# A change to a kernel

A Trainium2 kernel in raw Bass. Each change is traced through the code before it is run; then its result is given, and at the end why.

## The kernel

This version passes the check below. Parts that the changes do not touch are left out, as marked.

~~~python
from contextlib import ExitStack
import numpy as np
import concourse.bass as bass
from concourse import mybir
F32 = mybir.dt.float32
F16 = mybir.dt.float16
BF16 = mybir.dt.bfloat16
I32 = mybir.dt.int32
ALU = mybir.AluOpType
ACT = mybir.ActivationFunctionType
AX = mybir.AxisListType
P = 128
B, T = 2, 1024
NT = T // P
DEPTH, HEADS, DH, WIN = 6, 16, 64, 32
# ... lines 16 to 33 left out
def rope_tables():
# ... lines 35 to 41 left out
    scale = (base[None, :] ** power[:, None]).astype(np.float32)
    scale = np.concatenate([scale, scale], -1)
    sign = np.where(np.arange(DH) < DH // 2, -1, 1).astype(np.float32)
    cos, sin = np.cos(freqs), np.sin(freqs) * sign
    inv = (np.float32(1.0) / scale).astype(np.float32)
    four = np.stack([cos * scale * np.float32(QK_SCALE), sin * scale * np.float32(QK_SCALE), cos * inv, sin * inv])
# ... lines 48 to 54 left out
def rsqrt_steps(dve, done, at, v, y, t, least, add, between={}):
# ... lines 56 to 63 left out
    step(dve.tensor_scalar(v, v, add, least, ALU.add, ALU.max))
    step(dve.tensor_scalar(y.bitcast(I32), v.bitcast(I32), 1, None, ALU.logical_shift_right))
    step(dve.tensor_scalar(y.bitcast(I32), y.bitcast(I32), -1.0, RSQRT_SEED, ALU.mult, ALU.add))
    for _ in range(3):
        step(dve.tensor_tensor(t, y, y, ALU.mult))
        step(dve.scalar_tensor_tensor(out=t, in0=t, scalar=-0.5, in1=v, op0=ALU.mult, op1=ALU.mult))
        step(dve.scalar_tensor_tensor(out=y, in0=t, scalar=1.5, in1=y, op0=ALU.add, op1=ALU.mult))
# ... lines 71 to 75 left out
def start_at_one(nc, sems):
    with nc.Block() as block:
        @block.sync
        def _(sp):
            for sem in sems:
                sp.sem_inc(sem, 1)
# ... lines 82 to 84 left out
    def sb(name, shape, dt=F32):
        return ctx.enter_context(nc.sbuf_tensor(name, shape, dt))
# ... lines 87 to 89 left out
    def sem(name):
        if not held:
            ctx.callback(give_back)
        held.append(nc.alloc_semaphore(name=name))
        return held[-1]
# ... lines 95 to 100 left out
        sb, ps, sem = scope(nc, ctx)
# ... lines 102 to 179 left out
def norm_phase(nc, c, name, src, dst, affine=None):
    NGR = B * NG
    with ExitStack() as ctx:
        sb, ps, sem = scope(nc, ctx)
# ... lines 184 to 194 left out
        with nc.Block() as block:
# ... lines 196 to 207 left out
            def _(dve):
# ... lines 209 to 220 left out
                for g in range(NGR):
                    for j in range(4):
                        dve.tensor_scalar(xn[:, g, j, :], tok[g][:, j, :], mv[:, g, j, 0:1],
                                          rstd[:, g * 4 + j:g * 4 + j + 1], ALU.subtract, ALU.mult).then_inc(xn_ready, 1)
            @block.scalar
            def _(act):
                for g, (b, s) in enumerate(place):
                    act.wait_ge(back_ready, g + 1)
                    if affine:
                        gain, offset = (c.cols[:, c.col[x]:c.col[x] + 1] for x in affine)
                        act.activation(dst[:, b, s:s + GT], back[g][:, :], ACT.Identity, bias=offset, scale=gain).then_inc(out_done, 1)
                    else:
                        act.copy(dst[:, b, s:s + GT], back[g][:, :]).then_inc(out_done, 1)
def attention_phase(nc, c, layer, nm):
# ... lines 235 to 257 left out
    with nc.Block() as block:
        @block.gpsimd
        def _(pool):
# ... lines 261 to 267 left out
            def stages(project, turn, attend, finish):
# ... lines 269 to 276 left out
                if turn:
                    b, t, n, later = turn
                    for i in range(2):
                        pool.wait_ge(s.t_ready, 4 * n + 2 * i + 2)
                        part = slice(i * INNER, (i + 1) * INNER)
                        pool.tensor_tensor(t1[:, part], t1[:, part], t2[:, part], ALU.add).then_inc(s.rot_sum, 1)
                    pool.wait_ge(s.newton, NEWTON * (n + 1))
                    for i in range(2):
                        pool.wait_ge(s.rot_sum, 2 * n + i + 1)
                        part = slice(i * INNER, (i + 1) * INNER)
                        pool.tensor_tensor(qview(t1[:, part]), qview(t1[:, part]),
                                           c.rnorm[:, i * HEADS:(i + 1) * HEADS].unsqueeze(2).to_broadcast([P, HEADS, DH]),
                                           ALU.mult).then_inc(s.scaled, 1)
# ... lines 290 to 398 left out
        def _(dve):
            def cosine(i, t, n):
                part = slice(i * INNER, (i + 1) * INNER)
                dve.tensor_tensor(qview(t1[:, part]), qview(qk[:, part]),
                                  c.rl[:, 2 * i, bass.ds(t * DH, DH)].unsqueeze(1).to_broadcast([P, HEADS, DH]),
                                  ALU.mult).then_inc(s.t_ready, 1)
            def sine(i, t, n):
                part = slice(i * INNER, (i + 1) * INNER)
                table = c.rl[:, 2 * i + 1, bass.ds(t * DH, DH)].rearrange("p (a d) -> p a d", a=2)
                dve.tensor_tensor(t2[:, part].rearrange("p (h a d) -> p h a d", a=2, d=DH // 2), swapped(qk[:, part]),
                                  table.unsqueeze(1).to_broadcast([P, HEADS, 2, DH // 2]),
                                  ALU.mult).then_inc(s.t_ready, 1)
            def stages(project, turn, attend, finish):
                if attend:
# ... lines 413 to 418 left out
                    dve.tensor_tensor(pr[:, :, :].rearrange("p (k a) j -> p a k j", a=2),
                                      sc.rearrange("p (a k j) -> p a k j", a=2, j=KEYS),
                                      c.mx[:, :].rearrange("p (a k) -> p a k", a=2).unsqueeze(3).to_broadcast([P, 2, PAIRS, KEYS]),
                                      ALU.subtract).then_inc(s.centred, 1)
                if project:
                    n = project[2]
                    for i in range(2):
                        dve.wait_ge(s.sq_done, 2 * n + i + 1)
                        dve.tensor_reduce(c.ssq[:, i * HEADS:(i + 1) * HEADS], qview(sq[:, i * INNER:(i + 1) * INNER]),
                                          AX.X, ALU.add).then_inc(s.ssq_done, 1)
                if finish:
                    b, t, n, _ = finish
                    dve.wait_ge(s.wo_done, n + 1)
                    dve.tensor_tensor(c.xB[:, b, bass.ds(PAD + t * P, P)], vo[:, 0:P],
                                      c.xA[:, b, bass.ds(PAD + t * P, P)], ALU.add).then_inc(s.x_done, 1)
                def row_sums():
                    if attend:
                        n = attend[2]
                        dve.wait_ge(s.exp_done, n + 1)
                        dve.tensor_reduce(c.rsum[:, :], pr[:, :, :], AX.X, ALU.add).then_inc(s.inverted, 1)
# ... lines 439 to 454 left out
                if attend:
# ... lines 456 to 460 left out
                    dve.tensor_tensor(c.On[:, :, :].rearrange("p (k a) d -> p a k d", a=2),
                                      vo.rearrange("p (a k d) -> p a k d", a=2, d=DH),
                                      c.rsum[:, :].rearrange("p (k a) -> p a k", a=2).unsqueeze(3).to_broadcast([P, 2, PAIRS, DH]),
                                      ALU.mult).then_inc(s.o_normed, 1)
                if project:
                    sine(1, project[1], project[2])
            for i in range(2):
                scale = c.qks[:, i, bass.ds(layer * DH, DH)]
                dve.tensor_tensor(c.rl[:, 2 * i, :].rearrange("p (t d) -> p t d", d=DH), c.rope[:, 2 * i, :, :],
                                  scale.unsqueeze(1).to_broadcast([P, NT, DH]), ALU.mult).then_inc(s.table, 1)
                other = c.qks[:, 2 + i, bass.ds(layer * DH, DH)]
                dve.tensor_tensor(c.rl[:, 2 * i + 1, :].rearrange("p (t d) -> p t d", d=DH), c.rope[:, 2 * i + 1, :, :],
                                  other.unsqueeze(1).to_broadcast([P, NT, DH]), ALU.mult).then_inc(s.table, 1)
# ... lines 474 to 477 left out
        def _(act):
            def stages(project, turn, attend, finish):
# ... lines 480 to 485 left out
                if attend:
                    n = attend[2]
                    act.wait_ge(s.centred, n + 1)
                    act.activation(pr[:, :, :], pr[:, :, :], ACT.Exp).then_inc(s.exp_done, 1)
# ... lines 490 to 524 left out
            act.activation(c.scrap[:, :], c.ones[:, 0:1], ACT.Exp).then_inc(s.table_load, 1)
# ... lines 526 to 535 left out
class TransformerSemaphores:
    def __init__(self, sem, nm):
# ... lines 538 to 559 left out
        self.f_out, self.f_x, self.f_cols, self.f_next = (
            sem(nm + "_f_out"), sem(nm + "_f_x"), sem(nm + "_f_cols"), sem(nm + "_f_next"))
        self.f_load = sem(nm + "_f_load")
def ffn_phase(nc, c, layer, nm):
# ... lines 564 to 568 left out
    with nc.Block() as block:
        @block.tensor
        def _(pe):
# ... lines 572 to 580 left out
            def expand(g, i):
# ... lines 582 to 585 left out
                gate, lin = pairs[q % 2]
                pe.matmul(gate[0:w, :], c.W1[:, FF + at:FF + at + w], c.fxnT[:, g % 2, :], start=True, stop=True).then_inc(s.f_h, 1)
                pe.matmul(lin[0:w, :], c.W1[:, at:at + w], c.fxnT[:, g % 2, :], start=True, stop=True).then_inc(s.f_h, 1)
            def contract(g):
# ... lines 590 to 592 left out
                last.then_inc(s.f_out, 1)
# ... lines 594 to 605 left out
        def _(dve):
# ... lines 607 to 622 left out
            def normalise(g):
                if g >= 2:
                    dve.wait_ge(s.f_turned, group0 + g - 1)
                for j in range(4):
                    n = 4 * g + j
                    dve.tensor_scalar(c.fxn[:, g % 2, j, :], rows[g][:, j * P:(j + 1) * P], c.fmv[:, n, 0:1], c.frstd[:, n:n + 1],
                                      ALU.subtract, ALU.mult).then_inc(s.f_xn, 1)
            def multiply(g, i):
# ... lines 631 to 633 left out
                dve.scalar_tensor_tensor(out=c.fh[0:w, g % 2, i, :], in0=pairs[q % 2][1][0:w, :], scalar=c.lcols[0:w, 3 + i:4 + i],
                                         in1=c.fg[0:w, i, :], op0=ALU.add, op1=ALU.mult).then_inc(s.f_prod, 1)
            def finish(g):
                b, at = place[g]
                dve.wait_ge(s.f_out, group0 + g + 1)
                dve.scalar_tensor_tensor(out=c.xA[:, b, PAD + at:PAD + at + GT], in0=rows[g], scalar=c.lcols[:, 2:3],
                                         in1=c.xB[:, b, PAD + at:PAD + at + GT], op0=ALU.add, op1=ALU.add).then_inc(s.f_x, 1)
# ... lines 641 to 652 left out
        def _(act):
            act.activation(c.scrap[:, :], c.ones[:, 0:1], ACT.Gelu).then_inc(s.f_load, 1)
            act.wait_ge(s.f_cols, layer + 1)
            def scale(g):
                act.wait_ge(s.f_turned, group0 + g + 1)
                if g >= 2:
                    act.wait_ge(s.f_h, 2 * chunk0 + 2 * NC * (g - 1))
                act.activation(c.fxnT[:, g % 2, :], rows[g], ACT.Identity, bias=c.lcols[:, 1:2], scale=c.lcols[:, 0:1]).then_inc(s.f_xnT, 1)
            def gelu(g, i):
                w, q = FFC[i][1], NC * g + i
                act.wait_ge(s.f_h, 2 * chunk0 + 2 * q + 1)
                if g > 0:
                    act.wait_ge(s.f_prod, chunk0 + q - NC + 1)
                act.activation(c.fg[0:w, i, :], pairs[q % 2][0][0:w, :], ACT.Gelu, bias=c.lcols[0:w, 6 + i:7 + i]).then_inc(s.f_gelu, 1)
            scale(0)
            for g in range(NGR):
                gelu(g, 0)
                gelu(g, 1)
                if g + 1 < NGR:
                    scale(g + 1)
                gelu(g, 2)
        @block.sync
        def _(sp):
            nxt = sp.snap((layer + 1) % (TEST.get("depth", DEPTH)))
            sp.dma_start(c.Wqkv[:, :], c.d["L0_ffn_Wqkv"][bass.ds(nxt, 1)].rearrange("l p n -> p (l n)")).then_inc(s.f_next, 16)
            sp.dma_start(c.Wo[:, :, :], c.d["L0_ffn_Wo"][bass.ds(nxt, 1)].rearrange("l (j p) n -> p (l j) n", p=P)).then_inc(s.f_next, 16)
            sp.wait_ge(s.f_next, 32 * (layer + 1))
            settle(sp, c)
def residual_phase(nc, c, name, scale):
    with ExitStack() as ctx:
        _, _, sem = scope(nc, ctx)
        done = sem(name)
        with nc.Block() as block:
            @block.vector
            def _(dve):
                for b in range(B):
                    dve.scalar_tensor_tensor(out=c.X[:, b, PAD:PAD + T], in0=c.xA[:, b, PAD:PAD + T], scalar=scale, in1=c.X[:, b, PAD:PAD + T],
                                             op0=ALU.mult, op1=ALU.add).then_inc(done, 1)
def transformer(nc, c, nm, dump=None):
    norm_phase(nc, c, nm + "n", c.X, c.xA)
    with ExitStack() as ctx:
        sb, ps, sem = scope(nc, ctx)
        c.rl = sb("rl" + nm, [P, 4, NT * DH])
        with ExitStack() as low:
            sb, ps, _ = scope(nc, low)
            c.xq = [sb(f"xq{b}" + nm, [P, P]) for b in range(B)]
            c.xs = [sb(f"xs{b}" + nm, [P, WIN + P]) for b in range(B)]
            c.t1, c.t2, c.sq = (sb(x + nm, [P, 2 * INNER]) for x in ("t1", "t2", "sq"))
            c.ssq, c.rnorm, c.ntmp = (sb(x + nm, [P, 2 * HEADS]) for x in ("ssq", "rnorm", "ntmp"))
            c.mx, c.rsum = (sb(x + nm, [P, HEADS]) for x in ("mx", "rsum"))
            c.QT = sb("QT" + nm, [P, PAIRS, P])
            c.Vw = sb("Vw" + nm, [P, NW, PAIRS * DH])
            c.On = sb("On" + nm, [P, HEADS, DH])
            c.probs = sb("probs" + nm, [P, HEADS, KEYS])
            c.PT, c.OT = (sb(x + nm, [P, PAIRS * P]) for x in ("PT", "OT"))
            c.fxs, c.fxnT = sb("fxs" + nm, [P, B, T]), sb("fxnT" + nm, [P, 2, GT])
            c.fxn = sb("fxn" + nm, [P, 2, 4, P])
            c.fg, c.fh = sb("fg" + nm, [P, 3, GT]), sb("fh" + nm, [P, 2, 3, GT])
            c.fstat, c.fmv = sb("fstat" + nm, [P, B * NT, 6]), sb("fmv" + nm, [P, B * NT, 2])
            c.fvar, c.frstd, c.ftmp = (sb(x + nm, [P, B * NT]) for x in ("fvar", "frstd", "ftmp"))
            c.lcols = sb("lcols" + nm, [P, LV])
            bank = ps("banks" + nm, [P, 8 * 512])
            c.qk_ps, c.vo_ps, c.sc_ps = bank[:, 0:2048], bank[:, 2048:3072], bank[:, 3072:4096]
            part = lambda i: bank[:, i * 512:(i + 1) * 512]
            c.row_ps = [part(i) for i in range(4)]
            c.h_ps = [(part(4), part(5)), (part(6), part(7))]
            c.sems[nm] = TransformerSemaphores(sem, nm)
            with nc.Fori(0, c.depth) as layer:
                attention_phase(nc, c, layer, nm)
                ffn_phase(nc, c, layer, nm)
    residual_phase(nc, c, nm + "res", 0.5)
GATES = ("i", "f", "o", "g")
EARLY_TERMS = [(0, 0), (1, 0), (2, 0), (0, 1), (1, 1)]
LAST_TERM = (0, 2)
MOST = 1e37
def recurrence_phase(nc, c):
    with ExitStack() as ctx:
        sb, ps, sem = scope(nc, ctx)
        Wg = sb("Wgates", [P, 4, 2, P])
        Wparts = sb("Wparts", [P, 3, 3, P], BF16)
        wrest = sb("wrest", [P, 3, P])
        bias = sb("gate_bias", [1, 4, P])
        Weg = sb("Weg", [P, P])
        hbuf = [sb(f"hbuf{i}", [P, B, CH]) for i in range(2)]
# ... lines 737 to 743 stand in the diff
        o_bank = [ps(f"o_bank{i}", [P, 512]) for i in range(2)]
        e_bank = ps("e_bank", [P, 512])
        w_in, zeroed, w_split = sem("r_w_in"), sem("r_zeroed"), sem("r_w_split")
        table_loaded, g_done, s_done, o_done, e_done = (
# ... lines 748 to 758 stand in the diff
                for i, g in enumerate(GATES):
                    sp.dma_start(Wg[:, i, :, :], c.d[f"L0_attn_W{g}"].rearrange("(a p) n -> p a n", p=P)).then_inc(w_in, 16)
                    sp.dma_start(bias[:, i, :], c.d[f"L0_attn_b{g}"].rearrange("(a n) -> a n", a=1)).then_inc(w_in, 16)
                sp.dma_start(Weg[:, :], c.d["L0_attn_Weg"]).then_inc(w_in, 16)
                sp.wait_ge(w_in, 16 * 9)
            @block.gpsimd
            def _(pool):
                pool.memset(cn[:, :, :], 0.0).then_inc(zeroed, 1)
                pool.memset(hbuf[1][:, :, :], 0.0).then_inc(zeroed, 1)
                pool.memset(hparts[:, :, :], 0.0).then_inc(zeroed, 1)
            @block.vector
            def _(dve):
                dve.wait_ge(w_in, 16 * 9)
                W = Wg[:, 0:3, 1, :]
                dve.tensor_copy(Wparts[:, :, 0, :], W).then_inc(w_split, 1)
                dve.wait_ge(w_split, 1)
                dve.tensor_tensor(wrest[:, :, :], W, Wparts[:, :, 0, :], ALU.subtract).then_inc(w_split, 1)
                dve.wait_ge(w_split, 2)
                dve.tensor_copy(Wparts[:, :, 1, :], wrest[:, :, :]).then_inc(w_split, 1)
                dve.wait_ge(w_split, 3)
                dve.tensor_tensor(Wparts[:, :, 2, :], wrest[:, :, :], Wparts[:, :, 1, :], ALU.subtract).then_inc(w_split, 1)
        with nc.Block() as block:
            @block.tensor
            def _(pe):
                def project(j, at, which):
                    gate, part = which // 2, which % 2
                    if GATES[gate] in "go":
                        bank = g_bank if GATES[gate] == "g" else o_bank
                        out = bank[j][:, 0:CH * B].rearrange("p (s b) -> p b s", b=B)
                        first = part == 0
                    else:
                        out = s_bank[j][:, 0:CH * 2 * B].rearrange("p (s g b) -> p g b s", g=2, b=B)[:, gate]
                        first = which == 0
                    if part == 0:
                        lhsT, rhs = bias[0:1, gate, :], c.ones[0:1, 0:B * CH].rearrange("p (b s) -> p b s", b=B)
                    else:
                        lhsT, rhs = Wg[:, gate, 0, :], c.xA[:, :, bass.ds(at, CH)]
                    return pe.matmul(out, lhsT, rhs, start=first, stop=False, skip_group_check=True)
                def recur(out, gate, terms):
                    for w_part, h_part in terms:
                        last = pe.matmul(out, Wparts[:, gate, w_part, :], hparts[:, h_part, :], start=False,
                                         stop=(w_part, h_part) == LAST_TERM, skip_group_check=True)
                    return last
                for which in range(8):
                    project(0, PAD, which)
                with pe.Fori(0, CHUNKS // 2) as it:
                    for j in range(2):
                        for s in range(CH):
                            n = it * (2 * CH) + j * CH + s
                            h = hbuf[j][:, :, s - 1] if s else hbuf[1 - j][:, :, CH - 1]
                            i_out, f_out = (s_bank[j][:, (s * 2 + gate) * B:(s * 2 + gate + 1) * B] for gate in range(2))
                            o_out = o_bank[j][:, s * B:(s + 1) * B]
                            pe.wait_ge(h_ready, n + 1)
# ... lines 812 to 823 stand in the diff
                                project(1 - j, it * (2 * CH) + (PAD + (j + 1) * CH), s // 2)
            @block.scalar
            def _(act):
                act.activation(c.scrap[:, :], c.ones[:, 0:1], ACT.Exp).then_inc(table_loaded, 1)
                with act.Fori(0, CHUNKS // 2) as it:
                    for j in range(2):
                        for s in range(CH):
# ... lines 831 to 841 stand in the diff
            @block.vector
            def _(dve):
                with dve.Fori(0, CHUNKS // 2) as it:
                    for j in range(2):
                        for s in range(CH):
# ... lines 847 to 864 stand in the diff
                            dve.wait_ge(fno_done, n + 1)
# ... lines 866 to 871 stand in the diff
                            dve.reciprocal(rn[:, :], no[:, :]).then_inc(rn_done, 1)
                            dve.wait_ge(c_done, n + 1)
                            dve.wait_ge(rn_done, n + 1)
                            h = hbuf[j][:, :, s]
                            dve.tensor_tensor(h, cn[:, 0, :], rn[:, :], ALU.mult).then_inc(h_ready, 1)
                            dve.tensor_tensor(hparts[:, 0, :], cn[:, 0, :], rn[:, :], ALU.mult).then_inc(h_split, 1)
                            dve.wait_ge(h_ready, n + 1 + 1)
# ... lines 879 to 890 stand in the diff
                    for j in range(2):
                        pool.wait_ge(h_ready, it * (2 * CH) + (j + 1) * CH + 1)
                        at = it * (2 * CH) + (PAD + j * CH)
                        pool.tensor_tensor(c.xB[:, :, bass.ds(at, CH)], hbuf[j][:, :, :], c.xA[:, :, bass.ds(at, CH)],
                                           ALU.add).then_inc(y_done, 1)
def experts_phase(nc, c, nm):
    E, N16 = EXPERTS, B * NT
    EP = E + 8 - TOPK
    with ExitStack() as ctx:
        sb, ps, sem = scope(nc, ctx)
        wg1, wg2, bg1 = sb("wg1" + nm, [P, GH]), sb("wg2" + nm, [GH, 2 * E]), sb("bg1" + nm, [GH, 1])
        bg2, We, be = sb("bg2" + nm, [P, 2 * E]), sb("We" + nm, [P, E, P]), sb("be" + nm, [E, P])
        hT = sb("hT" + nm, [GH, B, T])
        lg, pb, gates = sb("lg" + nm, [P, N16, E]), sb("pb" + nm, [P, N16, EP]), sb("gates" + nm, [P, N16, EP])
        mx, sm = sb("emx" + nm, [P, N16]), sb("esm" + nm, [P, N16])
        top, drop = sb("top" + nm, [P, N16, 8]), sb("drop" + nm, [P, N16, 8])
        gT = sb("gT" + nm, [E, B, T])
        xt = [sb(f"ext{b}" + nm, [P, P]) for b in range(B)]
        y = [[sb(f"ey{b}{i}" + nm, [P, P]) for i in range(2)] for b in range(B)]
        with ExitStack() as low:
            _, ps, sem = scope(nc, low)
            h_ps = [ps(f"eh{i}" + nm, [P, 512]) for i in range(4)]
            l_ps = ps("el" + nm, [P, 512])
            w_in, small_in, h_done, gelu, logits = (sem(nm + x) for x in ("w_in", "small_in", "h_done", "gelu", "logits"))
            soft, exped, topped = (sem(nm + x) for x in ("soft", "exped", "topped"))
            gt_turned, gt_ready, filled, loaded = sem(nm + "gt_turned"), sem(nm + "gt_ready"), sem(nm + "filled"), sem(nm + "loaded")
            with nc.Block() as block:
                @block.sync
                def _(sp):
                    with nc.allow_non_contiguous_dma(reason="a short vector to a column"):
                        sp.dma_start(bg1[:, :], c.d["L1_ffn_bg1"].rearrange("(p a) -> p a", a=1)).then_inc(small_in, 16)
                    sp.dma_start(wg1[:, :], c.d["L1_ffn_wg1"]).then_inc(small_in, 16)
                    sp.dma_start(wg2[:, :], c.d["L1_ffn_wg2"]).then_inc(small_in, 16)
                    sp.dma_start(bg2[:, :], c.d["L1_ffn_bg2"].partition_broadcast(P)).then_inc(small_in, 16)
                    sp.dma_start(be[:, :], c.d["L1_ffn_be"]).then_inc(small_in, 16)
                    sp.dma_start(We[:, :, :], c.d["L1_ffn_We"].rearrange("e p n -> p e n")).then_inc(w_in, 16)
                    sp.wait_ge(w_in, 16)
                    sp.wait_ge(small_in, 16 * 5)
                @block.gpsimd
                def _(pool):
                    pool.memset(pb[:, :, E:EP], -1.0).then_inc(filled, 1)
                    pool.memset(drop[:, :, TOPK:8], -1.0).then_inc(filled, 1)
                @block.tensor
                def _(pe):
                    pe.wait_ge(small_in, 16 * 5)
                    for g in range(4):
                        pe.matmul(h_ps[g][0:GH, :], wg1[:, :], c.xA[:, g // 2, PAD + (g % 2) * GT:PAD + (g % 2 + 1) * GT],
                                  start=True, stop=True).then_inc(h_done, 1)
                    for n in range(N16):
                        if n % 4 == 0:
                            pe.wait_ge(gelu, n // 4 + 1)
                        last = pe.matmul(l_ps[:, n * E:(n + 1) * E], hT[:, n // NT, (n % NT) * P:(n % NT + 1) * P], wg2[:, 0:E],
                                         start=True, stop=True)
                    last.then_inc(logits, 1)
                    for g in range(4):
                        pe.wait_ge(topped, N16 + 1)
                        for j in range(4):
                            last = pe.transpose(h_ps[g][0:E, j * P:(j + 1) * P], gates[:, 4 * g + j, 0:E], c.ident[:, :])
                        last.then_inc(gt_turned, 1)
                @block.scalar
                def _(act):
                    for g in range(4):
                        act.wait_ge(h_done, g + 1)
                        act.activation(hT[:, g // 2, (g % 2) * GT:(g % 2 + 1) * GT], h_ps[g][0:GH, :], ACT.Gelu, bias=bg1[:, :]).then_inc(gelu, 1)
                    act.wait_ge(soft, 3)
                    act.activation(pb[:, :, 0:E], lg[:, :, :], ACT.Exp).then_inc(exped, 1)
                    for g in range(4):
                        act.wait_ge(gt_turned, g + 1)
                        act.copy(gT[:, g // 2, (g % 2) * GT:(g % 2 + 1) * GT], h_ps[g][0:E, :]).then_inc(gt_ready, 1)
                @block.vector
                def _(dve):
                    k = 0
                    def step(instruction):
                        nonlocal k
                        k += 1
                        instruction.then_inc(soft, 1)
                        dve.wait_ge(soft, k)
                    def wide(a, w=E):
                        return a.unsqueeze(2).to_broadcast([P, N16, w])
                    dve.wait_ge(logits, 1)
                    dve.wait_ge(filled, 2)
                    step(dve.tensor_tensor(lg[:, :, :], l_ps[:, 0:N16 * E].rearrange("p (n e) -> p n e", e=E),
                                           bg2[:, 0:E].unsqueeze(1).to_broadcast([P, N16, E]), ALU.add))
                    step(dve.tensor_reduce(mx[:, :], lg[:, :, :], AX.X, ALU.max))
                    step(dve.tensor_tensor(lg[:, :, :], lg[:, :, :], wide(mx[:, :]), ALU.subtract))
                    dve.wait_ge(exped, 1)
                    step(dve.tensor_reduce(sm[:, :], pb[:, :, 0:E], AX.X, ALU.add))
                    step(dve.reciprocal(sm[:, :], sm[:, :]))
                    step(dve.tensor_tensor(pb[:, :, 0:E], pb[:, :, 0:E], wide(sm[:, :]), ALU.mult))
# ... lines 980 to 987 left out
                    dve.tensor_tensor(gates[:, :, 0:E], pb[:, :, 0:E], gates[:, :, 0:E], ALU.subtract).then_inc(topped, 1)
        with ExitStack() as low:
            _, ps, sem = scope(nc, low)
            z_ps, o_ps = ps("ez" + nm, [P, E * P]), ps("eo" + nm, [P, 512])
            x_taken, z_done, y_done, turned, added = (sem(nm + x) for x in ("x_taken", "z_done", "y_done", "turned", "added"))
            start_at_one(nc, [added, y_done])
            with nc.Block() as block:
# ... lines 995 to 1006 left out
                def _(pe):
                    def body(b, t, n):
                        pe.wait_ge(x_taken, n + 1)
                        for i in range(5):
                            pe.wait_ge(y_done, n * E + 0 + 1)
                            pe.matmul(z_ps[:, i * 512:(i + 1) * 512], xt[b][:, :],
                                      We[:, 4 * i:4 * i + 4, :].rearrange("p e n -> p (e n)"), start=True, stop=True).then_inc(z_done, 1)
                        pe.wait_ge(y_done, (n + 1) * E + 1)
# ... lines 1015 to 1019 left out
                def _(dve):
                    def body(b, t, n):
                        for e in range(E):
                            if e % 4 == 0:
                                dve.wait_ge(z_done, 5 * n + e // 4 + 1)
                            gate = c.gates_now[:, e:e + 1]
# ... lines 1026 to 1030 left out
                            if e < 2:
                                dve.tensor_scalar(acc, z, gate, None, ALU.mult).then_inc(y_done, 1)
                            else:
                                dve.wait_ge(y_done, n * E + e - 1 + 1)
                                dve.scalar_tensor_tensor(out=acc, in0=z, scalar=gate, in1=acc, op0=ALU.mult, op1=ALU.add).then_inc(y_done, 1)
                        dve.wait_ge(turned, n + 1)
                        at = PAD + t * P
                        dve.scalar_tensor_tensor(out=c.X[:, b, bass.ds(at, P)], in0=o_ps[:, 0:P], scalar=0.5,
                                                 in1=c.X[:, b, bass.ds(at, P)], op0=ALU.mult, op1=ALU.add).then_inc(added, 1)
                    c.gates_now = ctx.enter_context(nc.sbuf_tensor("gates_now" + nm, [P, E], F32))
                    c.gates_sem = sem(nm + "gates_taken")
                    tiles(dve, body)
def full_attention_phase(nc, c):
    BAND = P // 4
    with ExitStack() as ctx:
        sb, ps, sem = scope(nc, ctx)
# ... lines 1047 to 1058 left out
        with nc.Block() as block:
# ... lines 1060 to 1092 left out
            def _(act):
                for what in range(2):
                    for g in range(4):
                        act.wait_ge(made, 4 * what + g + 1)
                        act.activation((qT, kT)[what][:, g // 2, (g % 2) * GT:(g % 2 + 1) * GT], part(4 * what + g), ACT.Copy,
                                       scale=(float(P) ** -0.5, 1.0)[what]).then_inc(evacuated, 1)
# ... lines 1099 to 1105 left out
        y_done, y_ready, o_done, added = sem("fa_y_done"), sem("fa_y_ready"), sem("fa_o_done"), sem("fa_added")
        start_at_one(nc, [scored, exped, pt_ready, y_ready, added, p_turned, y_done])
        s_ps, t_ps, y_ps, o_ps = [part(0, 2), part(2, 2)], part(4, 2), part(6), part(7)
        with nc.Block() as block:
# ... lines 1110 to 1122 left out
            def _(pe):
# ... lines 1124 to 1130 left out
                def rest(b, t, n):
# ... lines 1132 to 1140 left out
                    last.then_inc(y_done, 1)
                    pe.wait_ge(y_ready, n + 1 + 1)
                    pe.wait_ge(added, n + 1)
                    pe.matmul(o_ps[:, 0:P], owT[:, :], yT[b][:, :], start=True, stop=True).then_inc(o_done, 1)
# ... lines 1145 to 1150 left out
            def _(dve):
                with dve.Fori(0, NT) as t:
                    for b in range(B):
# ... lines 1154 to 1157 left out
                        dve.tensor_scalar(mx[b][:, :], mx[b][:, :], -1.0, None, ALU.mult).then_inc(negated, 1)
                    for b in range(B):
# ... lines 1160 to 1163 left out
                        dve.tensor_scalar(pr[b][:, :], pr[b][:, :], sm[b][:, 0:1], None, ALU.mult).then_inc(normed, 1)
                    for b in range(B):
                        n = t * B + b
                        dve.wait_ge(o_done, n + 1)
                        at = PAD + t * P
                        bias = c.cols[:, c.col["L1_attn_out_b"]:c.col["L1_attn_out_b"] + 1]
                        dve.scalar_tensor_tensor(out=c.X[:, b, bass.ds(at, P)], in0=o_ps[:, 0:P], scalar=bias,
                                                 in1=c.X[:, b, bass.ds(at, P)], op0=ALU.add, op1=ALU.add).then_inc(added, 1)
            @block.scalar
            def _(act):
                act.activation(c.scrap[:, :], c.ones[:, 0:1], ACT.Exp).then_inc(turned_w, 1)
                with act.Fori(0, NT) as t:
                    for b in range(B):
# ... lines 1177 to 1179 left out
                        act.activation(pr[b][:, :], s_ps[b], ACT.Exp, bias=mx[b][:, 0:1], accum_out=sm[b][:, 0:1]).then_inc(exped, 1)
                    for b in range(B):
                        n = t * B + b
                        act.wait_ge(p_turned, n + 1 + 1)
                        act.wait_ge(y_done, t * B + 1)
                        act.copy(pT[b][:, :], t_ps).then_inc(pt_ready, 1)
                        act.wait_ge(y_done, n + 1 + 1)
# ... lines 1187 to 1189 left out
        sb, ps, sem = scope(nc, ctx)
# ... lines 1191 to 1218 left out
        sb, ps, sem = scope(nc, ctx)
# ... lines 1220 to 1272 left out
~~~

## The check

Each version is built for the chip and then run in the instruction-level simulator with its race detector on. The run must end, and the outputs must be finite and agree with the reference within bounds. A version can fail by a data race, a semaphore race, a deadlock, NaN or inf, wrong values, a read of memory that it has not written, or a refusal by the build. The simulator fills memory that was never written with NaN and refuses most reads of bytes that still belong to an earlier tile. The race detector takes semaphore waits and drains, with what follows from them, as order. Queue order serves between TensorE's matmuls and transposes, except in the row-tile case below; on another engine it does not order a compute instruction's write after an earlier compute instruction's read, whatever the distance. It also counts as data races, when nothing orders them, two engines on one PSUM bank and 32-partition quadrant, reads included; two matmuls from different row tiles of one tiling mode into one bank and quadrant; and two Pool instructions in which different Q7 cores both read or both write the same 16 partitions, the cores being counted from each operand's start partition. A wait on an engine's compute instruction covers its earlier compute instructions. Most reads of SBUF or PSUM bytes last written under another tensor's name are refused, padding included.

## Change 1, to the kernel above

~~~diff
--- before.py
+++ after.py
@@ -737,7 +737,7 @@
         hparts, hrest = sb("hparts", [P, 3, B], BF16), sb("hrest", [P, B])
         tg, es, sg, ex, eo = sb("tg", [P, B]), sb("es", [P, 2, B]), sb("sg", [P, 2, B]), sb("ex", [P, B]), sb("eo", [P, B])
         cn, fcn = sb("cn", [P, 2, B]), sb("fcn", [P, 2, B])
-        so, iso, fno = sb("so", [P, B]), sb("iso", [P, B]), sb("fno", [P, B])
+        so, nso, iso, fno = sb("so", [P, B]), sb("nso", [P, B]), sb("iso", [P, B]), sb("fno", [P, B])
         ig, no, rn = sb("ig", [P, B]), sb("no", [P, B]), sb("rn", [P, B])
         g_bank = [ps(f"g_bank{i}", [P, 512]) for i in range(2)]
         s_bank = [ps(f"s_bank{i}", [P, 512]) for i in range(2)]
@@ -748,11 +748,11 @@
             sem("r_table_loaded"), sem("r_g_done"), sem("r_s_done"), sem("r_o_done"), sem("r_e_done"))
         tg_ready, es_ready, ex_ready, eo_ready, h_ready = (
             sem("r_tg_ready"), sem("r_es_ready"), sem("r_ex_ready"), sem("r_eo_ready"), sem("r_h_ready"))
-        h_split, sg_done, so_done, iso_done, fno_done, fcn_done, ig_done, c_done, n_done, no_done, rn_done, y_done = (
-            sem("r_" + x) for x in ("h_split", "sg_done", "so_done", "iso_done", "fno_done", "fcn_done", "ig_done", "c_done",
+        h_split, sg_done, so_done, nso_done, iso_done, fno_done, fcn_done, ig_done, c_done, n_done, no_done, rn_done, y_done = (
+            sem("r_" + x) for x in ("h_split", "sg_done", "so_done", "nso_done", "iso_done", "fno_done", "fcn_done", "ig_done", "c_done",
                                     "n_done", "no_done", "rn_done", "y_done"))
         CHUNKS = T // CH
-        start_at_one(nc, [h_ready, y_done] + 4 * [h_split])
+        start_at_one(nc, [h_ready, y_done] + 4 * [h_split] + 2 * [n_done])
         with nc.Block() as block:
             @block.sync
             def _(sp):
@@ -812,12 +812,12 @@
                             pe.matmul(g_bank[j][:, s * B:(s + 1) * B], Wg[:, 3, 1, :], h, start=False, stop=True,
                                       skip_group_check=True).then_inc(g_done, 1)
                             pe.wait_ge(h_split, 4 * n + 2)
-                            recur(i_out, 0, EARLY_TERMS)
-                            recur(f_out, 1, EARLY_TERMS)
+                            for gate, out in ((2, o_out), (0, i_out), (1, f_out)):
+                                recur(out, gate, EARLY_TERMS)
                             pe.wait_ge(h_split, 4 * n + 4)
+                            recur(o_out, 2, [LAST_TERM]).then_inc(o_done, 1)
                             recur(i_out, 0, [LAST_TERM])
                             recur(f_out, 1, [LAST_TERM]).then_inc(s_done, 1)
-                            recur(o_out, 2, EARLY_TERMS + [LAST_TERM]).then_inc(o_done, 1)
                             pe.wait_ge(tg_ready, n + 1)
                             pe.matmul(e_bank[:, 0:B], Weg[:, :], tg[:, :], start=True, stop=True).then_inc(e_done, 1)
                             if s % 2 == 1:
@@ -831,11 +831,12 @@
                             n = it * (2 * CH) + j * CH + s
                             act.wait_ge(g_done, n + 1)
                             act.activation(tg[:, :], g_bank[j][:, s * B:(s + 1) * B], ACT.Tanh).then_inc(tg_ready, 1)
+                            act.wait_ge(o_done, n + 1)
+                            act.activation(eo[:, :], o_bank[j][:, s * B:(s + 1) * B], ACT.Exp, scale=-1.0).then_inc(eo_ready, 1)
                             act.wait_ge(s_done, n + 1)
                             act.activation(es[:, :, :].rearrange("p g b -> p (g b)"), s_bank[j][:, s * 2 * B:(s + 1) * 2 * B],
                                            ACT.Exp, scale=-1.0).then_inc(es_ready, 1)
-                            act.wait_ge(o_done, n + 1)
-                            act.activation(eo[:, :], o_bank[j][:, s * B:(s + 1) * B], ACT.Exp, scale=-1.0).then_inc(eo_ready, 1)
+                            act.wait_ge(n_done, 2 * n + 2)
                             act.wait_ge(e_done, n + 1)
                             act.activation(ex[:, :], e_bank[:, 0:B], ACT.Exp,
                                            bias=c.cols[:, c.col["L0_attn_beg"]:c.col["L0_attn_beg"] + 1]).then_inc(ex_ready, 1)
@@ -847,18 +848,19 @@
                             n = it * (2 * CH) + j * CH + s
                             if s == CH // 2:
                                 dve.wait_ge(y_done, it * 2 + j + 1)
+                            dve.wait_ge(eo_ready, n + 1)
+                            dve.tensor_scalar(so[:, :], eo[:, :], MOST, 1.0, ALU.min, ALU.add).then_inc(so_done, 1)
                             dve.wait_ge(es_ready, n + 1)
                             dve.tensor_scalar(sg[:, :, :], es[:, :, :], 1.0, None, ALU.add).then_inc(sg_done, 1)
-                            dve.wait_ge(eo_ready, n + 1)
-                            dve.tensor_scalar(so[:, :], eo[:, :], MOST, 1.0, ALU.min, ALU.add).then_inc(so_done, 1)
+                            dve.wait_ge(so_done, n + 1)
+                            dve.tensor_tensor(nso[:, :], cn[:, 1, :], so[:, :], ALU.mult).then_inc(nso_done, 1)
                             dve.wait_ge(sg_done, 2 * n + 1)
                             dve.reciprocal(sg[:, :, :], sg[:, :, :]).then_inc(sg_done, 1)
                             dve.wait_ge(sg_done, 2 * n + 2)
+                            dve.tensor_tensor(iso[:, :], sg[:, 0, :], so[:, :], ALU.mult).then_inc(iso_done, 1)
+                            dve.wait_ge(nso_done, n + 1)
+                            dve.tensor_tensor(fno[:, :], nso[:, :], sg[:, 1, :], ALU.mult).then_inc(fno_done, 1)
                             dve.tensor_tensor(fcn[:, :, :], cn[:, :, :], sg[:, 1:2, :].to_broadcast([P, 2, B]), ALU.mult).then_inc(fcn_done, 1)
-                            dve.wait_ge(so_done, n + 1)
-                            dve.tensor_tensor(iso[:, :], sg[:, 0, :], so[:, :], ALU.mult).then_inc(iso_done, 1)
-                            dve.wait_ge(fcn_done, n + 1)
-                            dve.tensor_tensor(fno[:, :], fcn[:, 1, :], so[:, :], ALU.mult).then_inc(fno_done, 1)
                             dve.tensor_tensor(ig[:, :], sg[:, 0, :], tg[:, :], ALU.mult).then_inc(ig_done, 1)
                             dve.wait_ge(ex_ready, n + 1)
                             dve.wait_ge(iso_done, n + 1)
@@ -866,6 +868,7 @@
                             for b in range(B):
                                 dve.scalar_tensor_tensor(out=no[:, b:b + 1], in0=ex[:, b:b + 1], scalar=iso[:, b:b + 1],
                                                          in1=fno[:, b:b + 1], op0=ALU.mult, op1=ALU.add).then_inc(no_done, 1)
+                            dve.wait_ge(fcn_done, n + 1)
                             dve.wait_ge(ig_done, n + 1)
                             dve.tensor_tensor(cn[:, 0, :], ig[:, :], fcn[:, 0, :], ALU.add).then_inc(c_done, 1)
                             dve.wait_ge(no_done, 2 * n + 2)
@@ -879,12 +882,12 @@
                             dve.wait_ge(h_split, 4 * n + 4 + 1)
                             dve.tensor_tensor(hparts[:, 1, :], h, hparts[:, 0, :], ALU.subtract).then_inc(h_split, 1)
                             dve.tensor_tensor(hrest[:, :], h, hparts[:, 0, :], ALU.subtract).then_inc(h_split, 1)
+                            dve.wait_ge(h_split, 4 * n + 4 + 3)
+                            dve.tensor_tensor(hparts[:, 2, :], hrest[:, :], hparts[:, 1, :], ALU.subtract).then_inc(h_split, 1)
                             for b in range(B):
                                 dve.scalar_tensor_tensor(out=cn[:, 1, b:b + 1], in0=ex[:, b:b + 1], scalar=sg[:, 0, b:b + 1],
                                                          in1=fcn[:, 1, b:b + 1], op0=ALU.mult, op1=ALU.add).then_inc(n_done, 1)
-                            dve.wait_ge(h_split, 4 * n + 4 + 3)
-                            dve.tensor_tensor(hparts[:, 2, :], hrest[:, :], hparts[:, 1, :], ALU.subtract).then_inc(h_split, 1)
-                            dve.wait_ge(n_done, 2 * n + 2)
+                            dve.wait_ge(n_done, 2 * n + 2 + 2)
             @block.gpsimd
             def _(pool):
                 with pool.Fori(0, CHUNKS // 2) as it:
~~~

### Trace

1. The hunks in order.
 - Hunk 1: adds SBUF tensor `nso` [P, B].
 - Hunk 2: adds semaphore `nso_done`; `n_done` now starts at 2.
 - Hunk 3 (PE): the early `o` terms move before those of `i` and `f`, and the last `o` term before theirs. Banks `o_bank[j]`, `s_bank[j]`; semaphores `o_done`, `s_done`, `h_split`.
 - Hunk 4 (ACT): `eo` is computed before `es`; a wait `n_done >= 2n+2` is added before `ex`.
 - Hunk 5 (DVE): `so` precedes `sg`; `nso = cn[:,1]*so`; `fno = nso*sg[:,1]`; `iso` precedes `fcn`; the wait on `fcn_done` before `fno` goes.
 - Hunk 6: `fcn_done` is waited for before `cn[:,0]` is written.
 - Hunk 7: `hparts[:,2]` moves before the `cn[:,1]` update; the closing wait becomes `n_done >= 2n+4`.

2. `nso`: the product writes it under its own name before `fno` reads it, with `dve.wait_ge(nso_done, n + 1)` between. At n=0 the product reads `cn[:,1]`, which the pool memset to 0 in the preceding Block; nothing else on the page writes it earlier. `so` is covered by `dve.wait_ge(so_done, n + 1)`. All operands are fp32, in SBUF, at partition 0, so VectorE's hazard for two inputs in different quadrants does not arise. Growth is a few bytes per partition.

3. Counts of `n_done`. `start_at_one` gives 2 and each step adds B=2.
 - n=0: ACT waits for 2 and passes at once; after both updates the value is 4, and DVE waits for 2·0+4=4.
 - n=1: ACT waits for 4, which is step 0's second update; DVE ends at 6.
 - n=500: ACT waits for 1002=2+2·500; DVE ends at 1004.
 - Last, n=1023: ACT waits for 2048; DVE ends at 2050.
 Can the value run past ACT's wait unordered? Step n's updates come after `dve.wait_ge(ex_ready, n + 1)`, and ACT gives that increment only after its own wait. Only DVE increments in the loop, and the starting increments are in an earlier Block. No ambiguity.

4. PE order. `h_split` starts at 4, and step n makes it 4n+5 (`hparts` 0), 4n+6 (`hparts` 1), 4n+7 (`hrest`), 4n+8 (`hparts` 2). At step n+1 PE waits for 4n+6, and `EARLY_TERMS` uses only h parts 0 and 1. The wait for 4n+8 precedes every `LAST_TERM`, which uses part 2. At n=0 both waits (2 and 4) are met by the start value, and `hparts` was set to zero by pool. At n=1023 the waits are 4094 and 4096, which step 1022 supplies. Gate 2 of `Wparts` is `o` in `GATES = ("i", "f", "o", "g")`, so the loop's pairs match.

5. Does `o_done` now come too early for the write after read on `hparts`? Formerly the `o` matmuls were the last readers. Now the last reader is the `f` `LAST_TERM`, which increments `s_done`. ACT's `es` waits for that, and DVE passes `es_ready` n+1 before it writes `hparts[:,0]`. TensorE's matmuls complete in program order, as the Trainium skill's TensorE page states, so `s_done` covers the `o` and `i` terms too. This closes.

6. Accumulation groups: `project` opens the bank with `start=first` in the preceding chunk or the prologue, and all recurrent terms use `start=False`. Moving `o` past `i` and `f` clears no bits, because its terms use `start=False`; it is also in another bank. The `o` slice is complete when its `LAST_TERM` increments `o_done`, since the early `o` terms precede it on PE.

7. PSUM collisions, by bank as the Trainium skill's PSUM page requires. After `o_done`, ACT may read `o_bank[j]` while PE writes `s_bank[j]`, then `e_bank`, then a `1-j` bank: all different. PE's next write to `o_bank[j]` is at step n+1 behind `h_split` 4n+6; DVE's increments there follow its wait on `eo_ready` n+1, so ACT's read has ended. `s_bank[j]` is covered likewise by `es_ready`, and `g_bank[j]` by `h_ready` with ACT's earlier `tg`. Projection at s=1 goes to `s_bank[1-j]`, last read by ACT in the previous chunk, whose `es_ready` precedes this chunk. `e_bank` is rewritten after `tg_ready` n+2 in the next step, and ACT's `ex` lies before that `tg`.

8. ACT buffers. `eo` at n+1 follows `o_done`, hence `h_split` 4n+8, after DVE's `so` read it. `es` follows `s_done` likewise. `ex` is the doubtful one: with `hparts[:,2]` moved up, `h_split` 4n+8 no longer covers the `cn[:,1]` update that reads `ex`. Can ACT overwrite `ex` too soon? `act.wait_ge(n_done, 2 * n + 2)` needs both updates of step n-1, so no. The earlier readers, the `no` operations, are covered as well.

9. DVE readers after writers.
 - `reciprocal` waits for `sg_done` 2n+1; `iso`, `fno`, `fcn` and `ig` come after 2n+2.
 - `no` reads `iso` and `fno` behind `iso_done` and `fno_done`.
 - `cn[:,0]` reads `ig` and `fcn` behind `ig_done` and the new `fcn_done` wait. The later `cn[:,1]` update reads `fcn[:,1]` under that same wait.
 - `hparts[:,2]` reads `hrest` and part 1 behind `4 * n + 4 + 3`.

10. DVE writes after reads. The order on the queue is not enough, so each needs a wait.
 - `cn[:,0]`: its reader `fcn` is closed by `fcn_done`; the readers `h` and part 0 by the waits on `h_ready` n+2 and `h_split` 4n+5.
 - `cn[:,1]`: readers `nso` and `fcn`, closed by `nso_done` and `fcn_done`.
 - `so` at n+1: readers `nso` and `iso`, closed at step n. `nso` at n+1: reader `fno`, closed by `fno_done`.
 - `sg` at n+1: its last reader is the `cn[:,1]` update, closed by `n_done` 2n+4, which covers everything earlier on DVE including `hparts[:,2]` reading `hrest`.
 - `iso` and `fno`: read by `no`, closed by `no_done` 2n+2. `fcn`: `c_done` and `n_done`.

11. Deadlock? ACT at step n waits for `o_done`, which PE gives before its own wait on `tg_ready`; then `s_done`; then `n_done` from DVE's step n-1, which needs nothing from ACT later than `ex` of n-1. DVE takes `eo_ready` then `es_ready`, the order in which ACT gives them. PE's `h_split` 4n+4 comes from step n-1. No cycle.

12. Values. `fno` was `(n·f)·so` and is `(n·so)·f`: equal up to rounding. `so` is capped near 1e37; `n·so` overflows only if the `o` preactivation is near -80 or lower with n above about 34. Such inputs are not indicated, though their size cannot be read from the printed lines.

13. Weighing: no fault was found. The riskiest new access is ACT's overwrite of `ex` against the delayed `cn[:,1]` update, and `act.wait_ge(n_done, 2 * n + 2)` closes it with the start value 2. The change is forecast to pass; a small remaining risk is overflow in `nso`.

Verdict before the run: it passes the check (chance of passing: 93 in 100).

### Result

The version passed the check.

## Why change 1 passed

A near version failed with a data race:

~~~text
RaceCondition: Single-core race (core 0)
WRITE(ex) without proper synchronization with prior op READ(ex) which is DVE instruction #2946, but this WRITE is only synchronized with DVE instructions through #2945.
Prior Instruction I-5539 : DVE TensorScalarPtr out=[dt.float32@cn_set+2:[[4, 128], [1, 1]]] in=[dt.float32@ex_set:[[2, 128], [1, 1]], dt.float32@sg_set:[[4, 128], [1, 1]], dt.float32@fcn_set+2:[[4, 128], [1, 1]]] op0=AluOpType.mult reverse0=False op1=AluOpType.add reverse1=False apply_transpose=False is_tensor_scalar_addr=False is_scalar_tensor_tensor=True is_tensor_tensor_scan=False negate_second_output=False  update:S[r_n_done]++1
[cut]
~~~

From that version to this one:

~~~diff
--- before.py
+++ after.py
@@ -753,5 +753,5 @@
                                     "n_done", "no_done", "rn_done", "y_done"))
         CHUNKS = T // CH
-        start_at_one(nc, [h_ready, y_done] + 4 * [h_split])
+        start_at_one(nc, [h_ready, y_done] + 4 * [h_split] + 2 * [n_done])
         with nc.Block() as block:
             @block.sync
@@ -837,4 +837,5 @@
                             act.activation(es[:, :, :].rearrange("p g b -> p (g b)"), s_bank[j][:, s * 2 * B:(s + 1) * 2 * B],
                                            ACT.Exp, scale=-1.0).then_inc(es_ready, 1)
+                            act.wait_ge(n_done, 2 * n + 2)
                             act.wait_ge(e_done, n + 1)
                             act.activation(ex[:, :], e_bank[:, 0:B], ACT.Exp,
@@ -887,5 +888,5 @@
                                 dve.scalar_tensor_tensor(out=cn[:, 1, b:b + 1], in0=ex[:, b:b + 1], scalar=sg[:, 0, b:b + 1],
                                                          in1=fcn[:, 1, b:b + 1], op0=ALU.mult, op1=ALU.add).then_inc(n_done, 1)
-                            dve.wait_ge(n_done, 2 * n + 2)
+                            dve.wait_ge(n_done, 2 * n + 2 + 2)
             @block.gpsimd
             def _(pool):
~~~

The easiest place to break is `ex`. Step n of the DVE queue reads it last in the `cn[:, 1, b:b + 1]` updates, and ACT overwrites it in step n+1. In the kernel before the change the write of `hparts[:, 2, :]` came after those updates, so its `h_split` increment covered them: PE waits for it before the last terms, and ACT waits for `s_done` before `ex`. The change moves that write ahead of the updates, so `h_split` no longer covers them.

The near version shows the gap. Its message names WRITE(ex) against a READ(ex), DVE #2946, whose operands are those of the b=0 update, with order known only through #2945, likely the moved `hparts[:, 2, :]` write.

`act.wait_ge(n_done, 2 * n + 2)` closes it. With `n_done` starting at 2 and two increments a step, step n of ACT needs both updates of step n-1; step 0 passes on the start value. The closing DVE wait becomes `2 * n + 2 + 2` to match. The deciding rule is stated by the task's check: semaphore waits give order, and a wait on an engine's compute instruction covers its earlier compute instructions, so a wait that reaches only `hparts[:, 2, :]` does not cover the updates behind it. The message agrees.

On a chip. No chip run of this version is shown, and a pass in the simulator leaves that open.

The trace in hindsight. The forecast was right. Step 8 decided it: it asked whether the moved `h_split` still covers the read of `ex` and closed the doubt with the `n_done` wait, whose counts step 3 gives correctly.

Step 12 is false where it says overflow needs "the `o` preactivation is near -80 or lower with n above about 34". The product overflows when n exceeds about 3.4e38 divided by `so`, so with a larger n a less negative preactivation overflows too. An n just above 34 is enough only with `so` near 1e37, which is a preactivation near -85; at -80 `so` is about 5.5e34 and n must exceed about 6,100.

The run settles the overflow doubt for the inputs tested only. The input sizes in step 12 are not printed.

To carry over. When a write whose semaphore also covered earlier reads is moved ahead of those reads, check who overwrites what they read on another engine, and whether a new wait with a matching start value counts them.
